# A change to a kernel

A Trainium2 kernel in raw Bass for eight cores. Each change is traced through the code before it is run; then its result is given, and at the end why.

## The inputs

From the reference program:

~~~python
kernel_name = 'mk_rec_standalone_d1_rec_r8_22a765'
~~~

The reference program's inputs, by name, type and shape, before any split over the cores:

~~~text
r_numeric_feats: float32 [1024, 13]
r_user_input: int32 [1024]
r_item_input: int32 [1024]
r_categorical_feats: int32 [1024, 26]
L0_rec_user_emb: float32 [12500, 64]
L0_rec_item_emb: float32 [12500, 64]
L0_rec_cat_tables: float32 [26, 1250, 64]
L0_rec_num_W: float32 [13, 64]
L0_rec_num_b: float32 [13, 64]
L0_rec_Wc: float32 [4, 2624, 2624]
L0_rec_bc: float32 [4, 2624]
L0_rec_W0: float32 [2624, 1024]
L0_rec_b0: float32 [1024]
L0_rec_Wh: float32 [3, 1024, 1024]
L0_rec_bh: float32 [3, 1024]
L0_rec_Wf: float32 [3648, 1]
L0_rec_bf: float32 [1]
~~~

## The kernel

This version passes the check below. Parts that the changes do not touch are left out, as marked.

~~~python
import concourse.bass as bass
from concourse import mybir
from contextlib import ExitStack
P = 128
CORES = 8
BATCH = 1024
EMB, N_NUM, N_CAT, VOCAB, N_ROWS = 64, 13, 26, 1250, 12500
D = (2 + N_NUM + N_CAT) * EMB
MLP = 1024
NF = N_CAT + 2
FULL = D // P
HALF = D - FULL * P
HT = MLP // P
NUM0, CAT0 = 2 * EMB, (2 + N_NUM) * EMB
NUM_TILES = (CAT0 - NUM0 + P - 1) // P
L3_COLS = D + 2
SLOT = 2640
RAW, HEADS = 7, 4
BANK = 512
BLOCK = 32
# ... lines 21 to 27 stand in the diff
X0_GROUPS = [(0, 4), (4, 8), (8, 12), (12, 14)]
X_GROUPS = [(4 * q, 4 * q + 4) for q in range(5)] + [(20, 21)]
# ... lines 30 to 45 stand in the diff
        c0, c1 = self.spans[t]
        return self.at[c1] - self.at[c0]
    def pieces(self, t):
        n, w = len(self.tiles[t]), self.width(t)
        if n > 1 and t in self.cuts:
            return [(j * w, (j + 1) * w) for j in range(n)]
        if t in self.cuts:
# ... lines 53 to 60 stand in the diff
ALL_ROWS, H_ROWS = list(range(0, D, P)), list(range(0, MLP, P))
NUM_ORDER = singles(NUM_ROWS[:5]) + [[(NUM_ROWS[6], 6)], [(NUM_ROWS[5], 5)]]
X_ORDER = singles(ALL_ROWS[:19]) + [[(ALL_ROWS[20], 20)], [(ALL_ROWS[19], 19)]]
UP = singles(LOOKED_UP)
# ... lines 65 to 72 stand in the diff
    Phase("N0", ("wc", 0), "num", CROSS, 0, NUM_ORDER, half=5, cuts={6: TWOS}),
    Phase("L0", ("wc", 0), "x0", CROSS, 0, UP, cuts={13: TWOS}),
    Phase("Ma", ("w0", 0), "x0", [BANK], DENSE_BANK, UP_FIVES),
    Phase("Mb", ("w0", 0), "x0", [BANK], DENSE_BANK, UP_FIVES, col0=BANK),
    Phase("L1", ("wc", 1), "x1", CROSS, 0, X_ORDER, half=19, cuts={20: TWOS}),
    Phase("H0a", ("wh", 0), "h0", [BANK], DENSE_BANK, H_FOURS),
    Phase("H0b", ("wh", 0), "h0", [BANK], DENSE_BANK, H_FOURS, col0=BANK),
# ... lines 80 to 93 stand in the diff
        if (_name, _t) in INSIDE:
            TILES += [(PH[INSIDE[(_name, _t)]], _k) for _k in range(PH[INSIDE[(_name, _t)]].n_tiles)]
# ... lines 96 to 104 stand in the diff
    BIAS_ROW0[_name] = _row
    _row += _n
N_BIAS_ROWS = _row
L1_AT, L2_AT, H_AT = 0, 32, 64
N_HB = 8
HB = {"H0a": 0, "H0b": 1, "H1a": 2, "H1b": 3, "H2a": 4, "H2b": 5, "wf": 6}
# ... lines 111 to 147 stand in the diff
def groups_of(kind):
    return X0_GROUPS if kind in ("x0", "y") else H_GROUPS if kind[0] == "h" else X_GROUPS
def group_holding(kind, pos):
# ... lines 151 to 155 left out
def chunk_done(name, c):
    for i, (ph, t) in enumerate(TILES):
        if ph.name == name and ph.closes(t) and ph.spans[t][0] <= c < ph.spans[t][1]:
            return PE_BEFORE[i] + c - ph.spans[t][0] + 1
def build(nc, stream, table, small_in, fold, out):
    f32, f32r, i32 = mybir.dt.float32, mybir.dt.float32r, mybir.dt.int32
    ALU, ACT = mybir.AluOpType, mybir.ActivationFunctionType
    bias_dram = nc.dram_tensor("bias_parts", (2, N_BIAS_ROWS * P), f32, kind="Internal").ap()
    n_up = len(LOOKED_UP)
    with ExitStack() as ctx:
        def sb(name, shape, dt=f32):
            return ctx.enter_context(nc.sbuf_tensor(name, shape, dt))
        def sem(name):
            return ctx.enter_context(nc.semaphore(name))
        raw = sb("raw", [P, RAW, SLOT])
        w_lo = nc.alloc_sbuf_tensor_at("w_lo", [P, RAW, SLOT], f32r, offset=nc.sbuf_base - RAW * SLOT * 4)
# ... lines 172 to 178 stand in the diff
        small = sb("small", [P, SMALL_COLS])
        def part_of(name):
# ... lines 181 to 187 stand in the diff
        y_tmp = wfh[:, 0:BANK]
        wfc, ident = part_of("wfc"), part_of("ident")
        num_fold, feat = h[0:N_NUM + 1, 0:N_NUM * EMB], h[0:N_NUM + 1, N_NUM * EMB:N_NUM * EMB + P]
        bias, bias_hi, bias_lo = part_of("bias"), sb("bias_hi", [P, P], f32r), sb("bias_lo", [P, P], f32r)
        rows = sb("rows", [P, BANK], f32r)
# ... lines 193 to 199 stand in the diff
        s_f_hi, s_f, s_f_scaled = sem("s_f_hi"), sem("s_f"), sem("s_f_scaled")
        s_v_hi, s_v = sem("s_v_hi"), sem("s_v")
        s_bias_split, s_bias_out = sem("s_bias_split"), sem("s_bias_out")
        s_fw_bias, s_l3_bias, s_rows = sem("s_fw_bias"), sem("s_l3_bias"), sem("s_rows")
        s_sel, s_one = sem("s_sel"), sem("s_one")
        s_spread, s_wfh = sem("s_spread"), sem("s_wfh")
        s_num_mm, s_num = sem("s_num_mm"), sem("s_num")
        s_gather = [sem(f"s_gather{q}") for q in range(len(N_GATHERS))]
        s_raw = [sem(f"s_raw{r}") for r in range(RAW)]
        s_load = {(i, n): sem(f"s_load{i}_{n}") for i in IN_LOADS
                  for n in range(len(TILES[i][0].transfers(TILES[i][1])))}
        s_hi, s_lo, s_pe = sem("s_hi"), sem("s_lo"), sem("s_pe")
        kinds = ("x0", "x1", "h0", "x2", "h1", "h2")
# ... lines 213 to 219 stand in the diff
        s_chain = sem("s_chain")
        block = ctx.enter_context(nc.Block())
        def slot(buf, i, a, b, where=slice(0, P)):
            return buf[where, i % buf.shape[1], a:b]
        def loaded(i, piece):
            if i in IN_LOADS:
                return s_load[(i, piece)], 16
            return s_raw[i % RAW], 16 * len([j for j in range(i % RAW, i + 1, RAW) if j not in IN_LOADS])
# ... lines 228 to 230 left out
        def _(sp):
            sp.dma_start(small[:], small_in).then_inc(s_small, 16)
            for i, (ph, t) in enumerate(TILES):
                if i == SP_BIAS_OUT:
                    sp.wait_ge(s_bias_split, 2)
# ... lines 236 to 238 left out
                if i == SP_FW_BIAS:
                    sp.wait_ge(s_bias_out, 32)
                    for name, fw, n in (("M", fw_dense, MLP), ("L0", fw_cross, D)):
                        r0 = BIAS_ROW0[name] * P
                        sp.dma_start(fw[FW_ROWS:P, 0:n].bitcast(f32), bias_dram[:, r0:r0 + n]).then_inc(s_fw_bias, 16)
                if i == SP_ROWS:
                    for name, p0, n, w in (("L1", L1_AT, N_CROSS, XB), ("L2", L2_AT, N_CROSS, XB), ("H", H_AT, N_HB, BANK)):
                        r0 = BIAS_ROW0[name] * P
                        for part_no in range(2):
                            sp.dma_start(rows[p0 + part_no * n:p0 + (part_no + 1) * n, 0:w].bitcast(f32),
                                         bias_dram[part_no, r0:r0 + n * w].rearrange("(c k) -> c k", k=w)
                                         ).then_inc(s_rows, 16)
# ... lines 251 to 259 stand in the diff
            sp.wait_ge(s_res, 1)
            sp.dma_start(out.rearrange("p c -> c p"), res[:]).then_inc(s_stored, 16)
            sp.wait_ge(s_stored, 16)
        @block.gpsimd
        def _(pool):
            pool.wait_ge(s_idx_ok, 1)
            def gather(q, j, at):
                nc.gpsimd.indirect_dma_start(
                    out=x0[:, at:at + EMB], out_offset=None, in_=table,
                    in_offset=bass.IndirectOffsetOnAxis(ap=idx_ok[:, j:j + 1], axis=0)).then_inc(s_gather[q], 16)
# ... lines 270 to 273 left out
            pool.wait_ge(s_relu, RELU_NO["Mb"])
            for q, (a, b) in enumerate(X0_GROUPS):
                if q > 0:
                    pool.wait_ge(s_rest["y"], q)
                heads, rests = (s["x0"][:, a:b, :].rearrange("p t c -> p (t c)") for s in (st_hi, st_lo))
                nc.gpsimd.tensor_tensor(y_tmp[:, 0:(b - a) * P], heads, rests, ALU.add).then_inc(s_y_sum, 1)
# ... lines 280 to 283 left out
        def _(act):
# ... lines 285 to 288 left out
            def split_heads(kind, q):
# ... lines 290 to 296 left out
                    ins.then_inc(s_y, 1)
                    act.wait_ge(s_y, q + 1)
                else:
# ... lines 300 to 305 stand in the diff
            act.wait_ge(s_small, 16)
            f_heads()
            for i, (ph, t) in enumerate(TILES):
                at = (ph.name, t)
                if at == BIAS_HEADS:
                    nc.scalar.copy(bias_hi[0:N_BIAS_ROWS], bias[0:N_BIAS_ROWS]).then_inc(s_bias_split, 1)
                if at == V_SPLIT:
                    nc.scalar.copy(v[:], v_raw).then_inc(s_v_hi, 1)
                if at == NUM_OUT:
                    act.wait_ge(s_num_mm, 2)
                    nc.scalar.copy(x0[:, NUM0:NUM0 + 416], ps[:, DENSE_BANK, 0:416]).then_inc(s_num, 1)
                if at in FW_HEADS:
                    for c in range(PH[FW_HEADS[at]].n_chunks):
# ... lines 319 to 324 stand in the diff
                    act.wait_ge(s_pe, chunk_done(name, 0))
                    nc.scalar.activation(h[:, col0:col0 + BANK], ps[:, DENSE_BANK, :], ACT.Relu).then_inc(s_relu, 1)
                for kind, q in SPLITS.get(at, []):
                    split_heads(kind, q)
                if at == SCALE_F:
                    act.wait_ge(s_f_scaled, 1)
                    f_heads()
                if at in SPREAD_OUT:
                    c = SPREAD_OUT[at]
# ... lines 334 to 346 stand in the diff
        def _(dve):
            n_chain = [0]
            def link(ins):
# ... lines 350 to 352 left out
            def f_rests(times):
                dve.wait_ge(s_f_hi, times)
                nc.vector.tensor_tensor(f_blocks[:, :, 1, :], f_raw, f_blocks[:, :, 0, :], ALU.subtract
                                        ).then_inc(s_f, 1)
            def split_rests(kind, q):
                a, b = groups_of(kind)[q]
                z = ps[:, TURN_BANK, 0:(b - a) * P] if kind != "y" else y_tmp[:, 0:(b - a) * P]
                heads, rests = (s[stationary(kind)][:, a:b, :].rearrange("p t c -> p (t c)") for s in (st_hi, st_lo))
                dve.wait_ge(s_head[kind], q + 1)
                nc.vector.tensor_tensor(rests, z, heads, ALU.subtract).then_inc(s_rest[kind], 1)
            def x_read_out(layer, c):
                a, b = PH[layer].at[c], PH[layer].at[c + 1]
                z = ps[:, c, 0:b - a]
                dve.wait_ge(s_pe, chunk_done(layer, c))
                if layer == "L0":
                    dve.wait_ge(s_num, 2)
                if c == N_CROSS - 1 and layer != "L2":
# ... lines 370 to 391 stand in the diff
            n, wrap, at_row = (idx_f[:, k] for k in range(3))
            link(nc.vector.tensor_copy(n, idx))
            link(nc.vector.scalar_tensor_tensor(wrap, n, 0.0, size, ALU.is_lt, ALU.mult))
# ... lines 395 to 398 left out
            for i, (ph, t) in enumerate(TILES):
                at = (ph.name, t)
                if at == BIAS_RESTS:
# ... lines 402 to 404 left out
                    nc.vector.tensor_copy(sel[:], marks.unsqueeze(2).to_broadcast([P, N_HB, P])).then_inc(s_sel, 1)
                if at == V_SPLIT:
                    dve.wait_ge(s_v_hi, 1)
                    v_rest = v[3 * BLOCK:FW_ROWS]
                    nc.vector.tensor_tensor(v_rest, v_raw[3 * BLOCK:FW_ROWS], v_rest, ALU.subtract).then_inc(s_v, 1)
                if at == NUM_OUT:
                    dve.wait_ge(s_num_mm, 2)
                    nc.vector.tensor_copy(x0[:, NUM0 + 416:CAT0], ps[:, TURN_BANK, 0:416]).then_inc(s_num, 1)
                if at in FW_RESTS:
                    for c in range(PH[FW_RESTS[at]].n_chunks):
                        z, kept = fw_chunk(FW_RESTS[at], c)
                        block2 = slice(2 * BLOCK, 3 * BLOCK)
                        dve.wait_ge(s_fw_hi, FW_NO[FW_RESTS[at]] + c + 1)
                        nc.vector.tensor_tensor(kept[block2], z[block2], kept[block2], ALU.subtract).then_inc(s_fw, 1)
                if at in X_OUT:
                    for c in range(N_CROSS):
                        x_read_out(X_OUT[at], c)
                for kind, q in SPLITS.get(at, []):
                    split_rests(kind, q)
                if at == SCALE_F:
                    nc.vector.tensor_tensor(f_raw, f_raw, f_wf.unsqueeze(2).to_broadcast(
                        [P, NUM_TILES, BLOCK]), ALU.mult).then_inc(s_f_scaled, 1)
# ... lines 427 to 443 stand in the diff
                a, b = groups_of(kind)[q]
                before = IN_TURN.index((kind, q)) - 1
                if before < 0:
                    pe.wait_ge(s_num, 2)
                    pe.wait_ge(s_small, 16)
                elif (kind, q) == ("x0", 1):
                    pe.wait_ge(s_fw, FW_NO["NM"] + 2)
                else:
                    pe.wait_ge(s_rest[IN_TURN[before][0]], IN_TURN[before][1] + 1)
                if kind == "x0":
                    pe.wait_ge(s_gather[q], 16 * N_GATHERS[q])
                elif kind[0] == "x":
                    pe.wait_ge(s_x, X_DONE["L0" if kind == "x1" else "L1"] + chunk_reaching(b - 1))
                else:
                    pe.wait_ge(s_relu, 2 * int(kind[1]) + q + 1)
                src = {"x0": x0, "x1": x, "x2": x}.get(kind, h)
                for j, pos in enumerate(range(a, b)):
                    col = LOOKED_UP[pos] if kind == "x0" else pos * P
                    mm = nc.tensor.transpose(ps[:, TURN_BANK, j * P:(j + 1) * P], src[:, col:col + P], ident)
                mm.then_inc(s_turned[kind], 1)
# ... lines 464 to 468 left out
            def operands(ph):
                if ph.source == "num":
                    return f_blocks[:].rearrange("p t b c -> p t (b c)"), None
                return st_hi[stationary(ph.source)], st_lo[stationary(ph.source)]
# ... lines 473 to 479 left out
            def in_second_half(ph, t, c):
                return t == ph.half and c >= ph.n_chunks // 2
            def product(i, c, st, pos, moving, off, start=False, stop=False):
                ph, t = TILES[i]
                a, n = off + ph.at[c], ph.chunks[c]
                where = slice(0, P)
                if t == ph.half:
                    where = slice(HALF, P) if in_second_half(ph, t, c) else slice(0, HALF)
                    a -= ph.at[ph.n_chunks // 2] if in_second_half(ph, t, c) else 0
                return nc.tensor.matmul(ps[:, ph.bank0 + c, 0:n], st[where, pos, :], moving[where, a:a + n],
                                        start=start, stop=stop, skip_group_check=ph.name in ("L1", "L2"))
            def piece_with(i, c, off):
                ph, t = TILES[i]
                a = off + ph.at[c] - (ph.at[ph.n_chunks // 2] if in_second_half(ph, t, c) else 0)
                return PIECES_BEFORE[i] + 1 + [n for n, (_, b) in enumerate(ph.pieces(t)) if a < b][0]
            def rest_products(i):
                ph, t = TILES[i]
                hi = operands(ph)[0]
                slabs = slabs_of(ph, t)
                for j, (pos, off) in enumerate(slabs):
                    for c in chunks_of(ph, t):
# ... lines 501 to 506 stand in the diff
                    pe.wait_ge(s_fold, 16)
                    for c in range(2):
                        nc.tensor.matmul(ps[:, DENSE_BANK + c, 0:416], feat, num_fold[:, c * 416:(c + 1) * 416],
# ... lines 510 to 512 left out
                if at in SPREAD_PE:
                    c = SPREAD_PE[at]
                    pe.wait_ge(s_relu, RELU_NO["H0b"])
                    if c > 0:
                        pe.wait_ge(s_wfh, c)
# ... lines 518 to 520 left out
                num = ph.source == "num"
                hi, lo = operands(ph)
                heads = w_hi[:, i % HEADS]
                opens = t == 0
                chunks, slabs = chunks_of(ph, t), slabs_of(ph, t)
                first = opens
                if opens and ph.name in ("L1", "L2"):
                    pe.wait_ge(s_sel, 1)
                    pe.wait_ge(s_rows, 96)
                    for c in range(N_CROSS):
                        pe.wait_ge(s_x, X_DONE["L0" if ph.name == "L1" else "L1"] + c + 1)
                        bias_rows(ph, c, L1_AT if ph.name == "L1" else L2_AT, N_CROSS, c, False)
                    first = False
                if opens and ph.source[0] == "h":
                    pe.wait_ge(s_sel, 1)
                    pe.wait_ge(s_rows, 96)
                    if ph.name == "H0a":
                        pe.wait_ge(s_relu, RELU_NO["Mb"])
                    elif ph.name == "H0b":
# ... lines 540 to 547 stand in the diff
                    first = False
                if opens and ph.name == "NM":
                    pe.wait_ge(s_num, 2)
                    pe.wait_ge(s_rest["x0"], 1)
                if opens and ph.name in ("Ma", "Mb"):
                    pe.wait_ge(s_v, 1)
                    pe.wait_ge(s_fw_bias, 32)
                    if ph.name == "Ma":
                        pe.wait_ge(s_fw, FW_NO["NM"] + 2)
                    if ph.name == "Mb":
# ... lines 558 to 577 stand in the diff
                    steps = [(c, j) for c in chunks for j in range(len(slabs))]
                    if ph.spans[t] != (0, ph.n_chunks):
                        steps = [(c, j) for j in range(len(slabs)) for c in chunks]
                    for c, j in steps:
                        pos, off = slabs[j]
                        pe.wait_ge(s_lo, piece_with(i, c, off))
# ... lines 584 to 586 left out
                        mm = product(i, c, hi, pos, w_lo[:, i % RAW], off, stop=(j == len(slabs) - 1))
                        if j == len(slabs) - 1:
                            mm.then_inc(s_pe, 1)
                    continue
                for j, (pos, off) in enumerate(slabs):
                    for c in chunks:
# ... lines 593 to 612 stand in the diff
    import concourse.bacc as bacc
    from concourse.bass_utils import run_bass_kernel_spmd as run
    v = {k.replace("L0_rec_", "").replace("r_", "", 1) if k.startswith("r_") else k.replace("L0_rec_", ""):
         np.asarray(a) for k, a in inputs.items()}
    f4 = np.float32
    wf = v["Wf"][:, 0]
    w3t = np.zeros((1, D, L3_COLS), f4)
    w3t[0, :, :D] = v["Wc"][3].T
    w3t[0, :, D] = v["bc"][3]
    weights = {"wc": v["Wc"], "w0": v["W0"][None], "wh": v["Wh"], "w3t": w3t}
    blocks = []
# ... lines 624 to 630 stand in the diff
            tile[:HALF] = w[row:row + HALF, ph.col0:ph.col0 + split]
            tile[HALF:, :ph.cols - split] = w[row:row + HALF, ph.col0 + split:ph.col0 + ph.cols]
        else:
            tile = np.concatenate([w[row:row + P, ph.col0 + ph.at[c0]:ph.col0 + ph.at[c1]] for row, _ in ph.tiles[t]],
                                  axis=1)
        blocks += [tile[:, a:b].reshape(-1) for a, b in ph.transfers(t)]
    stream = np.concatenate(blocks)
    bias = np.zeros((N_BIAS_ROWS, P), f4)
    def place(name, b, shift=0):
        at = BIAS_ROW0[name] * P + shift
# ... lines 641 to 644 left out
    at = PH["L1"].at
# ... lines 646 to 650 left out
    marks = np.zeros((P, N_HB), f4)
# ... lines 652 to 656 left out
        fold[j, j * EMB:(j + 1) * EMB] = v["num_W"][j]
    fold[N_NUM] = v["num_b"].reshape(-1)
    feats = np.concatenate([v["numeric_feats"].T, np.ones((1, BATCH), f4)])
# ... lines 660 to 665 stand in the diff
    for j in range(N_NUM):
        f_in[j * EMB:(j + 1) * EMB, j] = v["num_W"][j]
    f_in[:n_rows, N_NUM] = v["num_b"].reshape(-1)
    f_scale[:n_rows] = wf[NUM0:CAT0]
    f_in[n_rows:], f_scale[n_rows:] = f_in[n_rows - HALF:n_rows], f_scale[n_rows - HALF:n_rows]
    f_in = f_in.reshape(NUM_TILES, P, BLOCK).transpose(1, 0, 2).reshape(P, NUM_TILES * BLOCK)
    f_scale = f_scale.reshape(NUM_TILES, P).T
    idx = np.concatenate([v["categorical_feats"], v["user_input"][:, None], v["item_input"][:, None]], axis=1)
    size = np.array([VOCAB] * N_CAT + [N_ROWS] * 2, f4)
    base = np.array([VOCAB * j for j in range(N_CAT)] + [N_CAT * VOCAB, N_CAT * VOCAB + N_ROWS], f4)
    idx_cst = np.ascontiguousarray(np.broadcast_to(np.stack([size, size - 1, base]), (P, 3, NF)))
    table = np.concatenate([v["cat_tables"].reshape(-1, EMB), v["user_emb"], v["item_emb"]])
# ... lines 678 to 680 left out
    fixed = {"idx_c": idx_cst.reshape(P, 3 * NF), "f": f_in, "bias": bias_cols, "ident": np.eye(P, dtype=f4),
             "marks": marks, "wfc": wf_col, "f_wf": f_scale}
    maps = []
# ... lines 684 to 690 stand in the diff
                     "fold": np.concatenate([fold, feats[:, mine]], axis=1)})
    nc = bacc.Bacc("TRN2", target_bir_lowering=False, num_devices=CORES)
# ... lines 693 to 698 left out
~~~

## The check

Each version is built for the chip and then run in the instruction-level simulator with its race detector on. The run must end, and the outputs must be finite and agree with the reference within bounds. A version can fail by a data race, a semaphore race, a deadlock, NaN or inf, wrong values, a read of memory that it has not written, or a refusal by the build. The simulator fills memory that was never written with NaN and refuses most reads of bytes that still belong to an earlier tile. The race detector takes semaphore waits and drains, with what follows from them, as order. Queue order serves between TensorE's matmuls and transposes, except in the row-tile case below; on another engine it does not order a compute instruction's write after an earlier compute instruction's read, whatever the distance. It also counts as data races, when nothing orders them, two engines on one PSUM bank and 32-partition quadrant, reads included; two matmuls from different row tiles of one tiling mode into one bank and quadrant; and two Pool instructions in which different Q7 cores both read or both write the same 16 partitions, the cores being counted from each operand's start partition. A wait on an engine's compute instruction covers its earlier compute instructions. Most reads of SBUF or PSUM bytes last written under another tensor's name are refused, padding included.

## Change 1, to the kernel above

~~~diff
--- before.py
+++ after.py
@@ -21,7 +21,7 @@
 FW_ROWS = P - 2
 DENSE_BANK, TURN_BANK = 6, 7
 CROSS = [438, 438, 436, 438, 438, 436]
-CROSS_L3 = [438, 438, 438, 438, 438, 436]
+CROSS_L3 = [512, 512, 512, 512, 404, 174]
 N_CROSS = 6
 XB = 438
 LOOKED_UP = [0] + list(range(CAT0, D, P))
@@ -30,16 +30,19 @@
 H_GROUPS = [(0, 4), (4, 8)]
 N_GATHERS = [8, 8, 8, 4]
 class Phase:
-    def __init__(self, name, weight, source, chunks, bank0, tiles, col0=0, half=None, spans=(), cuts=None, loads=None):
+    def __init__(self, name, weight, source, chunks, bank0, tiles, col0=0, half=None, spans=(), cuts=None, loads=None, stays_open=False):
         self.name, self.weight, self.source, self.chunks, self.bank0 = name, weight, source, chunks, bank0
         self.cols, self.col0, self.tiles, self.half = sum(chunks), col0, tiles, half
         self.at = [sum(chunks[:c]) for c in range(len(chunks) + 1)]
         self.n_tiles, self.n_chunks = len(tiles), len(chunks)
         self.spans = [(0, len(chunks))] * (len(tiles) - len(spans)) + list(spans)
         self.first_closing = len(tiles) - max(1, len(spans))
-        self.cuts, self.loads = cuts or {}, loads or {}
+        self.cuts, self.loads, self.stays_open = cuts or {}, loads or {}, stays_open
+        self.direct = ()
     def closes(self, t):
-        return t >= self.first_closing
+        return t >= self.first_closing and not self.stays_open
+    def size(self, t):
+        return len(self.tiles[t]) * self.width(t)
     def width(self, t):
         if t == self.half:
             return self.at[self.n_chunks // 2]
@@ -53,8 +56,24 @@
             ends = [self.at[c] for c in self.cuts[t]]
             return list(zip([0] + ends[:-1], ends))
         return [(0, n * w)]
+    def splits(self, t):
+        return [] if t in self.direct else self.pieces(t)
     def transfers(self, t):
-        return self.pieces(t) if t in self.loads else [(0, len(self.tiles[t]) * self.width(t))]
+        return self.pieces(t) if t in self.loads else [(0, self.size(t))]
+class FoldBlock(Phase):
+    def __init__(self, chunk, bank, direct=False, cuts=None):
+        slabs = [(row, pos) for pos, row in enumerate(NUM_ROWS)]
+        super().__init__(f"N3_{chunk}", ("w3t", 0), "num", [CROSS_L3[chunk]], bank, [slabs[:3], slabs[6:] + slabs[3:6]],
+                         col0=sum(CROSS_L3[:chunk]), cuts=cuts)
+        self.chunk, self.half_cols = chunk, (self.cols + 3) // 4 * 2
+        self.direct = (0, 1) if direct else ()
+    def offset(self, t, j):
+        return j * self.cols if t == 0 else 0 if j == 0 else self.half_cols + (j - 1) * self.cols
+    def size(self, t):
+        return self.offset(t, len(self.tiles[t]))
+    def pieces(self, t):
+        ends = [self.offset(t, j) for j in self.cuts.get(t, [len(self.tiles[t])])]
+        return list(zip([0] + ends[:-1], ends))
 def singles(rows, first=0):
     return [[(row, first + k)] for k, row in enumerate(rows)]
 NUM_ROWS = list(range(NUM0, CAT0, P))
@@ -65,8 +84,6 @@
 UP_FIVES = [[s for (s,) in UP[a:b]] for a, b in ((0, 5), (5, 10), (10, 14))]
 H_FOURS = [[s for (s,) in singles(H_ROWS)[a:b]] for a, b in H_GROUPS]
 NUM_PAIRS = [[(NUM_ROWS[k], k), (NUM_ROWS[k + 1], k + 1)] for k in (0, 2, 4)]
-L3_LAST = [s for (s,) in UP[-3:]]
-L3_SPANS = [(0, 2), (2, 4), (4, 5), (5, 6)]
 TWOS = [2, 4, 6]
 PHASES = [
     Phase("NM", ("w0", 0), "num", [BANK, BANK], DENSE_BANK, NUM_PAIRS[:2] + [[(NUM_ROWS[6], 6)], NUM_PAIRS[2]], half=2),
@@ -80,14 +97,14 @@
     Phase("L2", ("wc", 2), "x2", CROSS, 0, X_ORDER, half=19, cuts={20: TWOS}),
     Phase("H1a", ("wh", 1), "h1", [BANK], DENSE_BANK, H_FOURS),
     Phase("H1b", ("wh", 1), "h1", [BANK], DENSE_BANK, H_FOURS, col0=BANK),
-    Phase("N3", ("w3t", 0), "num", CROSS_L3, 0, NUM_ORDER, half=5, cuts={6: TWOS}),
     Phase("H2a", ("wh", 2), "h2", [BANK], DENSE_BANK, H_FOURS),
     Phase("H2b", ("wh", 2), "h2", [BANK], DENSE_BANK, H_FOURS, col0=BANK),
-    Phase("L3", ("w3t", 0), "y", CROSS_L3, 0, UP[:-3] + [L3_LAST] * 4, spans=L3_SPANS,
-          cuts={10: TWOS, 11: 0, 12: 0, 13: 0, 14: 0}, loads={11, 12, 13, 14})]
+    Phase("L3", ("w3t", 0), "y", CROSS_L3, 0, UP, stays_open=True),
+    FoldBlock(0, TURN_BANK), FoldBlock(1, DENSE_BANK), FoldBlock(2, TURN_BANK), FoldBlock(3, 0),
+    FoldBlock(4, DENSE_BANK, cuts={1: [2, 4]}), FoldBlock(5, 1, direct=True)]
 PH = {ph.name: ph for ph in PHASES}
-INSIDE = {("L1", 7): "Mb", ("L2", 7): "H0b", ("N3", 2): "H1b", ("L3", 3): "H2b"}
-ORDER = ["N0", "NM", "L0", "Ma", "L1", "H0a", "L2", "H1a", "N3", "H2a", "L3"]
+INSIDE = {("L1", 7): "Mb", ("L3", 8): "H2a", ("L3", 10): "H2b"}
+ORDER = ["N0", "NM", "L0", "Ma", "L1", "H0a", "H0b", "L2", "H1a", "H1b", "L3"] + [f"N3_{c}" for c in range(N_CROSS)]
 TILES = []
 for _name in ORDER:
     for _t in range(PH[_name].n_tiles):
@@ -96,9 +113,9 @@
         TILES.append((PH[_name], _t))
 PIECES_BEFORE, PE_BEFORE, AT_STREAM = [0], [0], [0]
 for _ph, _t in TILES:
-    PIECES_BEFORE.append(PIECES_BEFORE[-1] + len(_ph.pieces(_t)))
+    PIECES_BEFORE.append(PIECES_BEFORE[-1] + len(_ph.splits(_t)))
     PE_BEFORE.append(PE_BEFORE[-1] + (_ph.spans[_t][1] - _ph.spans[_t][0] if _ph.closes(_t) else 1))
-    AT_STREAM.append(AT_STREAM[-1] + P * len(_ph.tiles[_t]) * _ph.width(_t))
+    AT_STREAM.append(AT_STREAM[-1] + P * _ph.size(_t))
 IN_LOADS = [i for i, (_ph, _t) in enumerate(TILES) if len(_ph.transfers(_t)) > 1]
 BIAS_ROW0, _row = {}, 0
 for _name, _n in (("M", 8), ("L0", 21), ("L3", 21), ("L1", 21), ("L2", 21), ("H", 24), ("wf", 8)):
@@ -111,37 +128,41 @@
 TURNS = {("N0", 6): [("x0", 0)], ("L0", 2): [("x0", 1)], ("L0", 5): [("x0", 2)], ("L0", 8): [("x0", 3)],
          ("Ma", 2): [("x1", 0)], ("L1", 1): [("x1", 1)], ("L1", 3): [("x1", 2)], ("L1", 5): [("x1", 3)],
          ("Mb", 0): [("x1", 4)], ("L1", 8): [("x1", 5)], ("L1", 10): [("h0", 0)], ("L1", 12): [("h0", 1)],
-         ("L2", 0): [("x2", 0)], ("L2", 2): [("x2", 1)], ("L2", 4): [("x2", 2)], ("L2", 6): [("x2", 3)],
-         ("H0b", 0): [("x2", 4)], ("L2", 8): [("x2", 5)], ("L2", 11): [("h1", 0)], ("L2", 13): [("h1", 1)],
-         ("N3", 3): [("h2", 0)], ("N3", 5): [("h2", 1)]}
+         ("H0b", 0): [("x2", 0)], ("L2", 0): [("x2", 1)], ("L2", 2): [("x2", 2)], ("L2", 4): [("x2", 3)],
+         ("L2", 6): [("x2", 4)], ("L2", 8): [("x2", 5)], ("L2", 11): [("h1", 0)], ("L2", 13): [("h1", 1)],
+         ("L3", 3): [("h2", 0)], ("L3", 5): [("h2", 1)]}
 PLACES = [(ph.name, t) for ph, t in TILES]
 def later(at, n):
     return PLACES[PLACES.index(at) + n]
-SPLIT_AFTER = {("N0", 6): 1, ("Ma", 2): 1, ("L1", 1): 1, ("L2", 0): 0, ("L2", 2): 1}
+SPLIT_AFTER = {("N0", 6): 1, ("Ma", 2): 1, ("L1", 1): 1, ("H0b", 0): 1, ("L2", 0): 1}
 SPLITS = {later(at, SPLIT_AFTER.get(at, 2)): groups for at, groups in TURNS.items()}
 SPLITS.update({("L1", 15): [("y", 0)], ("L1", 17): [("y", 1)], ("L1", 19): [("y", 2)], ("L2", 9): [("y", 3)]})
 IN_TURN = [g for ph, t in TILES for g in TURNS.get((ph.name, t), [])]
-X_OUT = {("Ma", 2): "L0", ("L2", 0): "L1", ("N3", 0): "L2"}
+X_OUT = {("Ma", 2): "L0", ("H0a", 1): "L1", ("H1a", 1): "L2"}
 X_DONE = {"L0": 0, "L1": N_CROSS, "L2": 2 * N_CROSS}
-RELU_OUT = {("L1", 1): "Ma", ("L1", 8): "Mb", ("L2", 1): "H0a", ("L2", 8): "H0b", ("H1b", 0): "H1a", ("N3", 3): "H1b"}
+RELU_OUT = {("L1", 1): "Ma", ("L1", 8): "Mb", ("H0b", 1): "H0a", ("L2", 1): "H0b", ("H1b", 1): "H1a", ("L3", 1): "H1b"}
 RELU_NO = {"Ma": 1, "Mb": 2, "H0a": 3, "H0b": 4, "H1a": 5, "H1b": 6}
-BANK_AFTER = {"Mb": 1, "H1b": 5, "H2a": 6}
-LOGIT_OUT = {("L3", 2): [6], ("L3", 6): [7], ("L3", 14): [0, 1]}
-LOGIT_AT_END = [2, 3, 4, 5]
-FW_HEADS = {("NM", 1): "N0", ("L0", 1): "NM", ("H2a", 1): "N3"}
-FW_RESTS = {("NM", 2): "N0", ("L0", 1): "NM", ("H2a", 1): "N3"}
-FW_NO = {"N0": 0, "NM": 6, "N3": 8}
-LATE_RESTS, AFTER_LATE_RESTS = ("H2a", 1), ("L3", 0)
+BANK_AFTER = {"Mb": 1, "H1b": 5}
+FW_ORDER = [0, 1, 2, 3, 5, 4]
+LOGITS = ["H2a", "H2b"] + FW_ORDER
+LOGIT_OUT = {("L3", 10): ["H2a"], ("L3", 12): ["H2b"], ("N3_2", 0): [0], ("N3_3", 0): [1], "end": [2, 3, 5, 4]}
+FW_HEADS = {("NM", 1): "N0", ("L0", 1): "NM"}
+FW_RESTS = {("NM", 2): "N0", ("L0", 1): "NM"}
+FW_NO = {"N0": 0, "NM": 6}
+FW_PLAIN = {("N3_1", 1): [0], ("N3_2", 1): [1], ("N3_3", 1): [2], "end": [3, 5, 4]}
+V_FW = {("N3_1", 1): 0, ("N3_2", 1): 1, ("N3_3", 1): 2}
+LATE_RESTS = ("N3_4", 1)
+V_ROWS = 2 * BLOCK + 1
 NUM_PE, NUM_OUT = ("N0", 1), ("N0", 3)
 BIAS_HEADS, BIAS_RESTS, V_SPLIT = ("N0", 0), ("N0", 0), ("N0", 2)
 SCALE_F = ("L2", 16)
 SPREAD_PE = {("L2", 12): 0, ("L2", 15): 1}
 SPREAD_OUT = {("L2", 14): 0, ("L2", 17): 1}
-ONES_X = ("N3", 1)
-SP_BIAS_OUT, SP_FW_BIAS, SP_ROWS, SP_L3_BIAS = 12, 18, 20, 86
+ONES_X, FW_ZEROS = ("L3", 2), ("L3", 9)
+SP_BIAS_OUT, SP_FW_BIAS, SP_ROWS, SP_L3_BIAS = 12, 18, 20, PLACES.index(("L3", 9))
 SMALL_AT, _col = {}, 0
 for _name, _n in (("idx", NF), ("idx_c", 3 * NF), ("f", NUM_TILES * BLOCK), ("bias", P), ("ident", P), ("v", P),
-                  ("marks", N_HB), ("wfc", len(LOOKED_UP)), ("f_wf", NUM_TILES)):
+                  ("v_plain", P), ("marks", N_HB), ("wfc", len(LOOKED_UP)), ("f_wf", NUM_TILES)):
     SMALL_AT[_name] = (_col, _col + _n)
     _col += _n
 SMALL_COLS = _col
@@ -172,7 +193,9 @@
         w_hi = sb("w_hi", [P, HEADS, SLOT], f32r)
         x0, x = sb("x0", [P, D]), sb("x", [P, D + HALF])
         h = sb("h", [P, MLP])
-        st_hi = {"x0": sb("x0T_hi", [P, n_up, P], f32r), "x": sb("xT_hi", [P, FULL + 1, P], f32r),
+        xT_hi = sb("xT_hi", [P, FULL + 1, P], f32r)
+        fw_plain = nc.alloc_sbuf_tensor_at("fw_plain", [P, (FULL + 1) * P], f32, offset=nc.sbuf_base - (FULL + 1) * P * 4)
+        st_hi = {"x0": sb("x0T_hi", [P, n_up, P], f32r), "x": xT_hi,
                  "h": sb("hT_hi", [P, HT, P], f32r)}
         st_lo = {"x0": sb("x0T_lo", [P, n_up, P], f32r), "x": sb("xT_lo", [P, FULL + 1, P], f32r),
                  "h": sb("hT_lo", [P, HT, P], f32r)}
@@ -181,7 +204,7 @@
             return small[:, SMALL_AT[name][0]:SMALL_AT[name][1]]
         f_raw = part_of("f").rearrange("p (t c) -> p t c", c=BLOCK)
         f_blocks = sb("f_blocks", [P, NUM_TILES, 4, BLOCK], f32r)
-        f_wf, v_raw, v = part_of("f_wf"), part_of("v"), sb("v", [P, P], f32r)
+        f_wf, v_raw, v_plain, v = part_of("f_wf"), part_of("v"), part_of("v_plain"), sb("v", [P, P], f32r)
         fw_dense = st_hi["h"][:].rearrange("p t c -> p (t c)")
         fw_cross = st_hi["x"][:].rearrange("p t c -> p (t c)")
         wfh = sb("wfh", [P, MLP])
@@ -193,7 +216,7 @@
         marks, sel = part_of("marks"), sb("sel", [P, N_HB, P], f32r)
         idx, idx_ok = part_of("idx").bitcast(i32), sb("idx_ok", [P, NF], i32)
         idx_c, idx_f = part_of("idx_c").rearrange("p (k n) -> p k n", k=3), sb("idx_f", [P, 3, NF])
-        part, res = sb("part", [P, 8]), sb("res", [1, P])
+        part, res = sb("part", [P, len(LOGITS)]), sb("res", [1, P])
         one, warm = sb("one", [1, 1]), sb("warm", [1, 1])
         ps = ctx.enter_context(nc.psum_tensor("ps", [P, 8, BANK], f32))
         s_small, s_fold, s_idx_ok = sem("s_small"), sem("s_fold"), sem("s_idx_ok")
@@ -213,7 +236,8 @@
         s_turned = {k: sem(f"s_turned_{k}") for k in kinds}
         s_head = {k: sem(f"s_head_{k}") for k in kinds + ("y",)}
         s_rest = {k: sem(f"s_rest_{k}") for k in kinds + ("y",)}
-        s_fw_hi, s_fw = sem("s_fw_hi"), sem("s_fw")
+        s_fw_hi, s_fw, s_fw_plain, s_z = sem("s_fw_hi"), sem("s_fw"), sem("s_fw_plain"), sem("s_z")
+        s_direct, s_fw_zeros = sem("s_direct"), sem("s_fw_zeros")
         s_x, s_relu = sem("s_x"), sem("s_relu")
         s_y_sum, s_y = sem("s_y_sum"), sem("s_y")
         s_part, s_logit, s_res, s_stored = sem("s_part"), sem("s_logit"), sem("s_res"), sem("s_stored")
@@ -251,9 +275,10 @@
                 if i >= RAW:
                     sp.wait_ge(s_pe, pe_after(i - RAW))
                 if i == SP_L3_BIAS:
-                    r0 = BIAS_ROW0["L3"] * P
-                    sp.dma_start(fw_cross[FW_ROWS:P, 0:L3_COLS].bitcast(f32), bias_dram[:, r0:r0 + L3_COLS]
-                                 ).then_inc(s_l3_bias, 16)
+                    r0, n = BIAS_ROW0["L3"], BIAS_ROW0["L1"] - BIAS_ROW0["L3"]
+                    sp.dma_start(fw_plain[V_ROWS - 1:V_ROWS].rearrange("o (r c) -> o r c", c=P),
+                                 small_in[r0:r0 + n, SMALL_AT["bias"][0]:SMALL_AT["bias"][1]].rearrange(
+                                     "(o r) c -> o r c", o=1)).then_inc(s_l3_bias, 16)
                 for n, (a, b) in enumerate(ph.transfers(t)):
                     src = stream[AT_STREAM[i] + P * a:AT_STREAM[i] + P * b].rearrange("(p c) -> p c", p=P)
                     sp.dma_start(slot(raw, i, a, b), src).then_inc(loaded(i, n)[0], 16)
@@ -300,6 +325,12 @@
                     z = ps[:, TURN_BANK, 0:(b - a) * P]
                     act.wait_ge(s_turned[kind], q + 1)
                 nc.scalar.copy(st_hi[stationary(kind)][:, a:b, :].rearrange("p t c -> p (t c)"), z).then_inc(s_head[kind], 1)
+            def fw_copy(c):
+                ph = PH[f"N3_{c}"]
+                n = BLOCK if ph.direct else 2 * BLOCK
+                act.wait_ge(*((s_direct, 1) if ph.direct else (s_pe, chunk_done(ph.name, 0))))
+                nc.scalar.copy(fw_plain[0:n, ph.col0:ph.col0 + ph.cols], ps[0:n, ph.bank0, 0:ph.cols]
+                               ).then_inc(s_fw_plain, 1)
             act.dma_start(h[0:N_NUM + 1, 0:N_NUM * EMB + P], fold).then_inc(s_fold, 16)
             act.wait_ge(s_one, 1)
             nc.scalar.activation(warm[:], one[:], ACT.Sigmoid)
@@ -319,6 +350,8 @@
                         z, kept = fw_chunk(FW_HEADS[at], c)
                         act.wait_ge(s_pe, chunk_done(FW_HEADS[at], c))
                         nc.scalar.copy(kept[0:FW_ROWS], z[0:FW_ROWS]).then_inc(s_fw_hi, 1)
+                for c in FW_PLAIN.get(at, []):
+                    fw_copy(c)
                 if at in RELU_OUT:
                     name = RELU_OUT[at]
                     col0 = PH[name].col0
@@ -334,13 +367,14 @@
                     act.wait_ge(s_rest["y"], len(X0_GROUPS))
                     act.wait_ge(s_spread, c + 1)
                     nc.scalar.copy(wfh[:, c * BANK:(c + 1) * BANK], ps[:, DENSE_BANK, :]).then_inc(s_wfh, 1)
-                if i >= HEADS:
+                if i >= HEADS and ph.splits(t):
                     act.wait_ge(s_pe, pe_after(i - HEADS))
-                n_loaded = 0
-                for n, (a, b) in enumerate(ph.pieces(t)):
+                for n, (a, b) in enumerate(ph.splits(t)):
                     if n == 0 or i in IN_LOADS:
                         act.wait_ge(*loaded(i, n))
                     nc.scalar.copy(slot(w_hi, i, a, b), slot(raw, i, a, b)).then_inc(s_hi, 1)
+            for c in FW_PLAIN["end"]:
+                fw_copy(c)
             act.wait_ge(s_logit, 1)
             nc.scalar.activation(res[:], ps[0:1, TURN_BANK, 0:P], ACT.Sigmoid).then_inc(s_res, 1)
         @block.vector
@@ -370,22 +404,24 @@
                     nc.vector.scalar_tensor_tensor(x[:, D:D + HALF], z[:, b - a - HALF:], 1.0, x0[:, D - HALF:D],
                                                    ALU.add, ALU.mult)
                 nc.vector.scalar_tensor_tensor(x[:, a:b], z, 1.0, x0[:, a:b], ALU.add, ALU.mult).then_inc(s_x, 1)
-            def dense_logit(name):
-                ph = PH[name]
-                w = wfh[:, ph.col0:ph.col0 + BANK]
-                k = N_CROSS + ph.col0 // BANK
-                dve.wait_ge(s_wfh, 2)
-                dve.wait_ge(s_pe, chunk_done(name, 0))
-                nc.vector.scalar_tensor_tensor(w, ps[:, DENSE_BANK, :], 0.0, w, ALU.max, ALU.mult,
-                                               accum_out=part[:, k:k + 1]).then_inc(s_part, 1)
-            def cross_logit(c):
-                ph = PH["L3"]
-                a, b = ph.at[c], ph.at[c + 1]
-                if c == 0:
-                    dve.wait_ge(s_x, 3 * N_CROSS)
-                dve.wait_ge(s_pe, chunk_done("L3", c))
-                nc.vector.scalar_tensor_tensor(x[:, a:b], ps[:, c, 0:b - a], 1.0, x[:, a:b],
-                                               ALU.mult, ALU.mult, accum_out=part[:, c:c + 1]).then_inc(s_part, 1)
+            def logit(part_of_row):
+                k = LOGITS.index(part_of_row)
+                total = part[:, k:k + 1]
+                if part_of_row in ("H2a", "H2b"):
+                    ph = PH[part_of_row]
+                    dve.wait_ge(s_wfh, 2)
+                    dve.wait_ge(s_pe, chunk_done(ph.name, 0))
+                    w = wfh[:, ph.col0:ph.col0 + BANK]
+                    nc.vector.scalar_tensor_tensor(w, ps[:, DENSE_BANK, :], 0.0, w, ALU.max, ALU.mult, accum_out=total
+                                                   ).then_inc(s_part, 1)
+                else:
+                    c = part_of_row
+                    a, b = PH["L3"].at[c], PH["L3"].at[c + 1]
+                    if k == 2:
+                        dve.wait_ge(s_x, 3 * N_CROSS)
+                    dve.wait_ge(s_z, FW_ORDER.index(c) + 1)
+                    nc.vector.scalar_tensor_tensor(x[:, a:b], ps[:, c, 0:b - a], 1.0, x[:, a:b], ALU.mult, ALU.mult,
+                                                   accum_out=total).then_inc(s_part, 1)
             nc.vector.memset(one[:], 1.0).then_inc(s_one, 1)
             dve.wait_ge(s_small, 16)
             size, top, base = (idx_c[:, k] for k in range(3))
@@ -427,17 +463,17 @@
                     f_rests(2)
                 if at == ONES_X:
                     nc.vector.memset(x[:, D:L3_COLS], 1.0)
-                for c in LOGIT_OUT.get(at, []):
-                    if c >= N_CROSS:
-                        dense_logit("H2a" if c == N_CROSS else "H2b")
-                    else:
-                        cross_logit(c)
-                for n, (a, b) in enumerate(ph.pieces(t)):
+                if at == FW_ZEROS:
+                    last = PH[f"N3_{N_CROSS - 1}"]
+                    nc.vector.memset(fw_plain[BLOCK:2 * BLOCK, last.col0:last.col0 + last.cols], 0.0).then_inc(s_fw_zeros, 1)
+                for part_of_row in LOGIT_OUT.get(at, []):
+                    logit(part_of_row)
+                for n, (a, b) in enumerate(ph.splits(t)):
                     dve.wait_ge(s_hi, PIECES_BEFORE[i] + n + 1)
                     nc.vector.tensor_tensor(slot(w_lo, i, a, b), slot(raw, i, a, b), slot(w_hi, i, a, b),
                                             ALU.subtract).then_inc(s_lo, 1)
-            for c in LOGIT_AT_END:
-                cross_logit(c)
+            for part_of_row in LOGIT_OUT["end"]:
+                logit(part_of_row)
         @block.tensor
         def _(pe):
             def transposes(kind, q):
@@ -501,6 +537,47 @@
                         pe.wait_ge(s_lo, piece_with(i, c, off))
                         mm = product(i, c, hi, pos, w_lo[:, i % RAW], off, stop=ph.closes(t) and j == len(slabs) - 1)
                 mm.then_inc(s_pe, 1)
+            def fold_products(i, moving, ready, piece0):
+                ph, t = TILES[i]
+                st = operands(ph)[0]
+                z = ps[:, ph.bank0]
+                for j, (_, pos) in enumerate(ph.tiles[t]):
+                    a = ph.offset(t, j)
+                    pe.wait_ge(ready, piece0 + 1 + [n for n, (_, b) in enumerate(ph.pieces(t)) if a < b][0])
+                    if t == 1 and j == 0:
+                        w = ph.half_cols
+                        nc.tensor.matmul(z[:, 0:w], st[0:HALF, pos, :], moving[0:HALF, a:a + w], start=False, stop=False)
+                        mm = nc.tensor.matmul(z[:, w:ph.cols], st[HALF:P, pos, :], moving[HALF:P, a:a + ph.cols - w],
+                                              start=False, stop=False)
+                    else:
+                        mm = nc.tensor.matmul(z[:, 0:ph.cols], st[:, pos, :], moving[:, a:a + ph.cols],
+                                              start=(t == 0 and j == 0 and ready is s_hi),
+                                              stop=(t == 1 and j == len(ph.tiles[t]) - 1 and ready is s_lo))
+                return mm
+            def fold_rests(i):
+                fold_products(i, w_lo[:, i % RAW], s_lo, PIECES_BEFORE[i]).then_inc(s_pe, 1)
+            def fold_directly(i):
+                ph, t = TILES[i]
+                z, w = ps[0:BLOCK, ph.bank0], ph.half_cols
+                pe.wait_ge(*loaded(i, 0))
+                for j, (_, pos) in enumerate(ph.tiles[t]):
+                    a = ph.offset(t, j)
+                    if t == 1 and j == 0:
+                        nc.tensor.matmul(z[:, 0:w], f_raw[0:HALF, pos, :], raw[0:HALF, i % RAW, a:a + w],
+                                         start=False, stop=False)
+                        nc.tensor.matmul(z[:, w:ph.cols], f_raw[HALF:P, pos, :], raw[HALF:P, i % RAW, a:a + ph.cols - w],
+                                         start=False, stop=False)
+                    else:
+                        last = t == 1 and j == len(ph.tiles[t]) - 1
+                        mm = nc.tensor.matmul(z[:, 0:ph.cols], f_raw[:, pos, :], raw[:, i % RAW, a:a + ph.cols],
+                                              start=(t == 0 and j == 0), stop=last)
+                        if last:
+                            mm.then_inc(s_direct, 1)
+            def v_fw(c):
+                ph = PH[f"N3_{c}"]
+                pe.wait_ge(s_fw_plain, FW_ORDER.index(c) + 1)
+                nc.tensor.matmul(ps[:, c, 0:ph.cols], v_plain[0:V_ROWS], fw_plain[0:V_ROWS, ph.col0:ph.col0 + ph.cols],
+                                 start=False, stop=True).then_inc(s_z, 1)
             for i, (ph, t) in enumerate(TILES):
                 at = (ph.name, t)
                 if at == NUM_PE:
@@ -540,8 +617,10 @@
                         pe.wait_ge(s_relu, RELU_NO["H0a"])
                     elif ph.name == "H1a":
                         pe.wait_ge(s_wfh, 2)
+                    elif ph.name == "H2a":
+                        pe.wait_ge(s_relu, RELU_NO["H1b"])
                     elif ph.name == "H2b":
-                        pe.wait_ge(s_part, 1)
+                        pe.wait_ge(s_part, LOGITS.index("H2a") + 1)
                     else:
                         pe.wait_ge(s_relu, BANK_AFTER[ph.name])
                     bias_rows(ph, 0, H_AT, N_HB, HB[ph.name], True)
@@ -558,20 +637,37 @@
                         pe.wait_ge(s_relu, BANK_AFTER["Mb"])
                     nc.tensor.matmul(ps[:, DENSE_BANK, :], v[:], fw_dense[:, ph.col0:ph.col0 + BANK], start=True, stop=False)
                     first = False
-                if at == ("L0", ph.n_tiles - 1) or (opens and ph.name == "L3"):
+                if at == ("L0", ph.n_tiles - 1):
                     pe.wait_ge(s_v, 1)
-                    if ph.name == "L0":
-                        pe.wait_ge(s_fw_bias, 32)
+                    pe.wait_ge(s_fw_bias, 32)
+                    for c in range(N_CROSS):
+                        nc.tensor.matmul(ps[:, c, 0:ph.chunks[c]], v[:], fw_cross[:, ph.at[c]:ph.at[c + 1]],
+                                         start=False, stop=False)
+                    first = False
+                if isinstance(ph, FoldBlock):
+                    if opens and ph.bank0 < N_CROSS:
+                        pe.wait_ge(s_part, LOGITS.index(ph.bank0) + 1)
+                    elif opens and ph.chunk == 0:
+                        pe.wait_ge(s_rest["h2"], len(H_GROUPS))
+                    elif opens and ph.chunk == 1:
+                        pe.wait_ge(s_part, LOGITS.index("H2b") + 1)
+                    elif opens:
+                        pe.wait_ge(s_fw_plain, max(k + 1 for k, c in enumerate(FW_ORDER[:ph.chunk])
+                                                   if PH[f"N3_{c}"].bank0 == ph.bank0))
+                    if at in V_FW:
+                        if V_FW[at] == 0:
+                            pe.wait_ge(s_l3_bias, 16)
+                        v_fw(V_FW[at])
+                    if t in ph.direct:
+                        fold_directly(i)
                     else:
-                        pe.wait_ge(s_l3_bias, 16)
-                    for c in range(N_CROSS):
-                        if ph.name == "L3":
-                            pe.wait_ge(s_fw, FW_NO["N3"] + c + 1)
-                        nc.tensor.matmul(ps[:, c, 0:ph.chunks[c]], v[:], fw_cross[:, ph.at[c]:ph.at[c + 1]],
-                                         start=ph.name == "L3", stop=False)
-                    first = False
+                        pe.wait_ge(s_f, 2)
+                        fold_products(i, heads, s_hi, PIECES_BEFORE[i])
+                        if at != LATE_RESTS:
+                            fold_rests(i)
+                    continue
                 if num:
-                    pe.wait_ge(s_f, 2 if ph.name == "N3" else 1)
+                    pe.wait_ge(s_f, 1)
                 else:
                     pe.wait_ge(s_rest[ph.source], max(group_holding(ph.source, pos) for pos, _ in slabs) + 1)
                 if ph.closes(t) and ph.n_chunks > 1:
@@ -593,20 +689,22 @@
                         pe.wait_ge(s_hi, piece_with(i, c, off))
                         if first and j == 0 and ph.name == "L0":
                             pe.wait_ge(s_fw, FW_NO["N0"] + c + 1)
-                        if first and j == 0 and ph.name == "N3":
+                        if first and j == 0 and ph.name == "L3":
                             pe.wait_ge(s_x, X_DONE["L2"] + c + 1)
                         product(i, c, hi, pos, heads, off, start=(first and j == 0))
                     if lo is not None:
                         for c in chunks:
                             product(i, c, lo, pos, heads, off)
-                if at == AFTER_LATE_RESTS:
-                    rest_products(i - 1)
-                if at != LATE_RESTS:
-                    rest_products(i)
-            for k in list(range(N_CROSS, 8)) + list(range(N_CROSS)):
-                pe.wait_ge(s_part, k - N_CROSS + 1 if k >= N_CROSS else k + 3)
-                mm = nc.tensor.matmul(ps[0:1, TURN_BANK, 0:P], part[:, k:k + 1], ident, start=(k == N_CROSS),
-                                      stop=(k == N_CROSS - 1))
+                rest_products(i)
+            pe.wait_ge(s_fw_zeros, 1)
+            v_fw(3)
+            v_fw(5)
+            fold_rests(PLACES.index(LATE_RESTS))
+            v_fw(4)
+            for k in range(len(LOGITS)):
+                pe.wait_ge(s_part, k + 1)
+                mm = nc.tensor.matmul(ps[0:1, TURN_BANK, 0:P], part[:, k:k + 1], ident, start=(k == 0),
+                                      stop=(k == len(LOGITS) - 1))
             mm.then_inc(s_logit, 1)
 def kernel(**inputs):
     import numpy as np
@@ -624,7 +722,13 @@
     for ph, t in TILES:
         w = weights[ph.weight[0]][ph.weight[1]]
         c0, c1 = ph.spans[t]
-        if t == ph.half:
+        if isinstance(ph, FoldBlock) and t == 1:
+            row, n, c0 = ph.tiles[t][0][0], ph.half_cols, ph.col0
+            half = np.zeros((P, n), f4)
+            half[:HALF] = w[row:row + HALF, c0:c0 + n]
+            half[HALF:, :ph.cols - n] = w[row:row + HALF, c0 + n:c0 + ph.cols]
+            tile = np.concatenate([half] + [w[row:row + P, c0:c0 + ph.cols] for row, _ in ph.tiles[t][1:]], axis=1)
+        elif t == ph.half:
             row = ph.tiles[t][0][0]
             split = ph.at[ph.n_chunks // 2]
             tile = np.zeros((P, split), f4)
@@ -660,6 +764,9 @@
     v_in = np.zeros((4, BLOCK, BATCH), f4)
     v_in[:, :N_NUM + 1] = feats
     v_in = v_in.reshape(P, BATCH)
+    v_plain = v_in.copy()
+    v_plain[2 * BLOCK:] = 0
+    v_plain[V_ROWS - 1] = 1
     v_in[FW_ROWS:] = 1
     n_rows = N_NUM * EMB
     f_in, f_scale = np.zeros((NUM_TILES * P, BLOCK), f4), np.ones(NUM_TILES * P, f4)
@@ -684,7 +791,7 @@
     for core in range(CORES):
         mine = slice(core * P, (core + 1) * P)
         small = np.zeros((P, SMALL_COLS), f4)
-        own = {"idx": np.ascontiguousarray(idx[mine].astype(np.int32)).view(f4), "v": v_in[:, mine]}
+        own = {"idx": np.ascontiguousarray(idx[mine].astype(np.int32)).view(f4), "v": v_in[:, mine], "v_plain": v_plain[:, mine]}
         for name, a in {**fixed, **own}.items():
             small[:, SMALL_AT[name][0]:SMALL_AT[name][1]] = a
         maps.append({"stream": stream, "table": np.ascontiguousarray(table), "small_in": small,
~~~

### Trace

1. The diff, hunk by hunk.
 - `CROSS_L3` becomes [512, 512, 512, 512, 404, 174]. `Phase` gains `stays_open`, `direct`, `size`, `splits`; `FoldBlock` is new.
 - Phases: N3 becomes six blocks N3_0..N3_5 in banks 7, 6, 7, 0, 6, 1. L3 is 14 single tiles that stay open. H0b and H1b move into `ORDER`; H2a and H2b go inside L3.
 - Tables: `TURNS`, `X_OUT`, `RELU_OUT`, `LOGIT_OUT`, `FW_PLAIN`, `V_FW`, `LATE_RESTS`.
 - SBUF: `fw_plain` is an f32 alias of xT_hi; `v_plain` lies in `small`; `part` widens.
 - Semaphores: s_fw_plain, s_z, s_direct, s_fw_zeros.
 - SP: the L3 bias is loaded from `small_in`. ACT: `fw_copy`. DVE: `logit`, the zero memset. PE: `fold_products`, `fold_directly`, `v_fw`, the new tail. Host: tile packing and `v_plain`.

2. Widths. D = 41*64 = 2624, FULL = 20, HALF = 64. The sum 512*4+404+174 is 2626 = L3_COLS. at = [0,512,1024,1536,2048,2452,2626]. Each chunk fits a 512-word bank. An L3 single tile is 2626 ≤ SLOT 2640. fw_plain has 21*128 = 2688 columns, which covers 2626.

3. FoldBlock sizes. NUM_TILES = (960-128+127)//128 = 7. Tile 0 holds positions 0,1,2: 1536 columns. Tile 1 holds position 6, then 3,4,5. half_cols = (512+3)//4*2 = 256, so the size is 256+1536 = 1792. For 404: 407//4*2 = 202; for 174: 177//4*2 = 88. With 88, the second half takes 86 columns, as the host's `half[HALF:, :ph.cols - n]` does. Offsets j=1 at half_cols agree with the concatenation. `cuts={1:[2,4]}` gives ends offset(1,2) = 202+404 = 606 and offset(1,4) = 1414, the size. The PE lookup uses `a < b`: a = 0 and 202 go to piece 0, 606 and 1010 to piece 1. The slots and stream agree.

4. Counts for direct tiles. `splits` is empty for N3_5, so s_hi and s_lo add nothing. PE_BEFORE adds 1 for tile 0, and for tile 1 adds spans[1] - spans[0] = 1. Does PE increment s_pe in `fold_directly`? It does not; only s_direct, on the last product. N3_5 is the last in ORDER, and pe_after is asked for i - RAW or i - HEADS. Nothing lies after it in TILES, so its two missing increments are never awaited. `fw_copy(5)` awaits s_direct. N3_4 tile 1 delays its increment to the tail, yet ACT's N3_5 tiles have no splits, and SP needs only tiles seven earlier. No wait reaches these.

5. s_pe for L3: with `stays_open`, each tile adds 1 through rest_products. `mm.then_inc(s_pe, 1)` in rest_products stands for non-closing tiles, and chunk steps are skipped because closes is false. stop is false throughout, and `v_fw` supplies stop=True. For N3 blocks, first_closing = 1, so tile 1 closes: `chunk_done` is PE_BEFORE[i]+1. `fold_rests` increments once. These agree.

6. Bank use. L3 occupies banks 0..5. N3_3 uses bank 0 and N3_5 bank 1, opened after `s_part >= LOGITS.index(bank)+1`: bank 0 gives 3, bank 1 gives 4. LOGITS is [H2a,H2b,0,1,2,3,5,4]. LOGIT_OUT has 0 at ("N3_2",0) and 1 at ("N3_3",0) on DVE. Chunk 0 needs s_z ≥ 1, from v_fw(0) at ("N3_1",1) on PE, which needs s_fw_plain ≥ 1, from ACT at ("N3_1",1) before its splits; that copy needs s_pe after N3_0 tile 1, whose PE work is earlier.
 DVE at ("N3_2",0) waits for v_fw(0) before producing that tile's rests. PE reaches v_fw(0) at N3_1 tile 1, before N3_2. ACT's copy stands at N3_1 tile 1, before its heads. No cycle.
 At ("N3_3",0) DVE needs s_z ≥ 2, from v_fw(1) at ("N3_2",1); ACT's copy 1 is there too and needs N3_1 done. PE N3_3 opens with s_part ≥ 3, given at DVE N3_2,0. That closes.

7. The other openings. N3_2 bank 7: FW_ORDER[:2] with bank 7 is chunk 0, so s_fw_plain ≥ 1. N3_4, bank 6: FW_ORDER[:4] holds chunk 1, giving 2. N3_1 waits s_part ≥ 2 (H2b), given by DVE at ("L3",12). N3_0, bank 7, waits s_rest["h2"] ≥ 2. The transposes for h2 are at L3,3 and L3,5, so splits fall two places later. The last reader of bank 7 is that DVE subtraction; ACT's head read precedes it through s_head.
 The final logit uses bank 7: it starts after s_part ≥ 1 only. Bank 7 was read by ACT for chunk 2's copy, but v_fw(3) awaited s_fw_plain ≥ 4 on PE before. That orders it.

8. fw_plain aliasing xT_hi. Alias offset: `nc.sbuf_base - (FULL+1)*P*4`, immediately after xT_hi is created. 21*128*4 = 10752 bytes, a multiple of 32, so the address matches if sbuf_base is the allocation end, as `w_lo` uses it. Who reads last under xT_hi? stationary("y") is "x0": the line `s["x0"][:, a:b, :]` for the y sum shows st x0. So xT_hi is last read by L2 as x2. Writes to fw_plain start with FW_ZEROS at ("L3",9) on DVE, the bias DMA on SP, then fw_copy on ACT. SP at L3,9 has waited for s_pe of the tile seven earlier, which is past L2. DVE at L3,9 has waited s_hi, from ACT, which waited for pe_after four earlier; that is past L2 as well.

9. A read of unwritten or foreign bytes? v_fw reads `fw_plain[0:65, cols]`: rows 0–63 by fw_copy (64 rows; chunk 5 gets 32 rows plus zeros in 32–63), row 64 by the bias DMA. The DMA writes n = 21 rows of 128, all 2688 columns of partition 64. All are f32 under fw_plain. The zeros cover columns 2452..2626. For chunks 0..4, the f_blocks stationary has 4*32 = 128 columns, so z rows 0–31 are heads and 32–63 the rests; both are copied. v_plain rows 0–63 repeat the features, with rows above zeroed and row 64 = 1. Correct sums follow: lo moving adds into both.

10. dtype legality. v_fw multiplies f32 by f32: plain. fold_directly uses f_raw (f32) and raw f32, both f32. It reads f_raw after SCALE_F at L2,16; is the DVE write ordered? PE has waited `s_f` ≥ 2 in N3_0, and f_rests(2) follows the scaling on DVE. The s_f wait covers the earlier DVE write.
 Row tiling: f_raw[0:64] against f_raw[64:128] write disjoint column ranges of bank 1 from two row tiles, into one bank and quadrant. Is that the collision the check names?

11. For the half tile, `moving[0:HALF]` and `moving[HALF:P]` are K=64 products at row positions 0 and 64. fold_products sends them back to back into `z[:, 0:w]` and `z[:, w:cols]`, the same bank. The Trainium skill's PSUM page states that different row tiles may not access one PSUM bank at the same time, and that software must synchronise. In the old code the half tile sent halves to different chunks: `in_second_half` chooses c ≥ n_chunks//2, hence different banks. Here t=1, j=0 puts rows 0–63 and 64–127 in bank 7 with no wait between the two matmuls. Nothing in the `if t == 1 and j == 0` branch orders them; the rests repeat this after a wait on s_lo only.

12. Does a wait intervene by chance? The first matmul carries no then_inc, and no engine sees its completion before the second is issued. Queue order serves between TensorE's matmuls and transposes, except between different row tiles of one tiling mode in one bank and quadrant. M = 128 writes all four quadrants, so both touch each quadrant. Every FoldBlock repeats it. The full-array matmuls around are in a different tiling mode; this pair is in the same 64-row mode.

13. Remaining places. The h2 transposes at L3 need s_relu 5 and 6, from RELU_OUT at H1b,1 and L3,1; both precede L3,3. ONES_X at L3,2 writes x[:, 2624:2626] before the logits. X_OUT for L2 sits at H1a,1, ahead of the L3 opening's s_x wait; L2's products are complete there. No earlier stop appears.

14. Forecast: the build should accept the operands and the waits form no cycle. The fault that occurs on every schedule is the pair of 64-row matmuls, from row tiles 0 and 64, into one bank and its quadrants in N3_0 tile 1, unordered. The race detector should report it as a PSUM bank conflict.

Verdict before the run: it fails with a data race (chance of passing: 10 in 100).

### Result

The version failed with a data race.

~~~text
PsumBankConflict: PSUM bank conflict (core 0): PE WRITE(ps) and the earlier PE WRITE(ps) both use PSUM bank 7, partitions 0-31, and nothing orders them: the earlier instruction is PE instruction #1717 and engine PE is only synchronized with PE instructions through #1674. PSUM collision: two Tensor Engine matmuls from different row tiles (stationary operands at SBUF partitions 0 and 64, tiling mode 64x128) write the same PSUM bank quadrant (partitions 0-127 and 0-127) without ordering. The PE array runs different row tiles of one tiling mode concurrently; on trn2 this is NRT error 1004 (PSUM_COLLISION) at 4 or more fp32 columns per matmul and silently wrong sums at 1-2 columns.
Prior Instruction I-4250 :  PE Matmult wait:S[s_hi]>=109 out=[dt.float32@ps_set+3584:[[4096, 128], [1, 256]]] in=[dt.float32r@w_hi_set:[[10560, 64], [1, 256]], dt.float32r@f_blocks_set+768:[[896, 64], [1, 128]]] start_tensor_calc=False stop_tensor_calc=False tile_size=(64, 128) tile_position=(0, 0) 
Current Instruction I-4251 :  PE Matmult out=[dt.float32@ps_set+3840:[[4096, 128], [1, 256]]] in=[dt.float32r@w_hi_set+675840:[[10560, 64], [1, 256]], dt.float32r@f_blocks_set+58112:[[896, 64], [1, 128]]] start_tensor_calc=False stop_tensor_calc=False tile_size=(64, 128) tile_position=(64, 0) 
~~~

## Trying a fix

Steps 10 to 12 name this fault: instructions I-4250 and I-4251, at row positions 0 and 64, both write bank 7 unordered. Each later half product, of heads, rests or `fold_directly`, must wait for the one before it, since rests return to row 0 in the same bank.

~~~diff
--- before.py
+++ after.py
@@ -238,5 +238,5 @@
         s_rest = {k: sem(f"s_rest_{k}") for k in kinds + ("y",)}
         s_fw_hi, s_fw, s_fw_plain, s_z = sem("s_fw_hi"), sem("s_fw"), sem("s_fw_plain"), sem("s_z")
-        s_direct, s_fw_zeros = sem("s_direct"), sem("s_fw_zeros")
+        s_direct, s_fw_zeros, s_half = sem("s_direct"), sem("s_fw_zeros"), sem("s_half")
         s_x, s_relu = sem("s_x"), sem("s_relu")
         s_y_sum, s_y = sem("s_y_sum"), sem("s_y")
@@ -538,4 +538,11 @@
                         mm = product(i, c, hi, pos, w_lo[:, i % RAW], off, stop=ph.closes(t) and j == len(slabs) - 1)
                 mm.then_inc(s_pe, 1)
+            n_half = [0]
+            def half_product(z_part, st_part, moving_part):
+                if n_half[0] > 0:
+                    pe.wait_ge(s_half, n_half[0])
+                ins = nc.tensor.matmul(z_part, st_part, moving_part, start=False, stop=False)
+                ins.then_inc(s_half, 1)
+                n_half[0] += 1
             def fold_products(i, moving, ready, piece0):
                 ph, t = TILES[i]
@@ -547,7 +554,6 @@
                     if t == 1 and j == 0:
                         w = ph.half_cols
-                        nc.tensor.matmul(z[:, 0:w], st[0:HALF, pos, :], moving[0:HALF, a:a + w], start=False, stop=False)
-                        mm = nc.tensor.matmul(z[:, w:ph.cols], st[HALF:P, pos, :], moving[HALF:P, a:a + ph.cols - w],
-                                              start=False, stop=False)
+                        half_product(z[:, 0:w], st[0:HALF, pos, :], moving[0:HALF, a:a + w])
+                        half_product(z[:, w:ph.cols], st[HALF:P, pos, :], moving[HALF:P, a:a + ph.cols - w])
                     else:
                         mm = nc.tensor.matmul(z[:, 0:ph.cols], st[:, pos, :], moving[:, a:a + ph.cols],
@@ -564,8 +570,6 @@
                     a = ph.offset(t, j)
                     if t == 1 and j == 0:
-                        nc.tensor.matmul(z[:, 0:w], f_raw[0:HALF, pos, :], raw[0:HALF, i % RAW, a:a + w],
-                                         start=False, stop=False)
-                        nc.tensor.matmul(z[:, w:ph.cols], f_raw[HALF:P, pos, :], raw[HALF:P, i % RAW, a:a + ph.cols - w],
-                                         start=False, stop=False)
+                        half_product(z[:, 0:w], f_raw[0:HALF, pos, :], raw[0:HALF, i % RAW, a:a + w])
+                        half_product(z[:, w:ph.cols], f_raw[HALF:P, pos, :], raw[HALF:P, i % RAW, a:a + ph.cols - w])
                     else:
                         last = t == 1 and j == len(ph.tiles[t]) - 1
~~~

Each half product raises `s_half` once, and the next waits for the running count in PE program order, the late rests of N3_4 included. That is 5 * 4 + 2 = 22 increments, each issued before its wait, so no cycle arises. Operands, offsets and `s_pe` counts stay unchanged. The added semaphore should fit. The remaining risk is a second fault later in the fold blocks or the tail, which the first run never reached. Chance of passing: 77 in 100.

The patched version passed the check.

The pass confirms that the version ends clean with a wait before each half product after the first; the patched version was not run on a chip. It cures the fault and keeps the half-row packing. The statement made with the patch, that "Each later half product" must wait, is too strong: between blocks in different banks, N3_0 and N3_1 for one, no wait is needed. No run tested the waits before the rests, or those in `fold_directly`, alone. Given up is the overlap within a pair.

## Why change 1 failed

The rule that decides the case is in the Trainium skill's PSUM page: different row tiles may not write one bank and quadrant at once, and software has to order them. Before the change, `product` sent one half to the chunks c < n_chunks // 2 and the other to c ≥ n_chunks // 2, hence to different banks. The hazard is real on the chip: the page measured error 1004 at 4 or more fp32 columns, and these products write 86 or more.

The trace in hindsight. Steps 10 to 12 decided it, and step 14 placed it in N3_0 tile 1, which the wait for `s_hi` in the message fits: 108 pieces come before that tile.

Step 12 says "Every FoldBlock repeats it": true of the half-row pair, but N3_5's `fold_directly` writes 32 partitions, so "M = 128 writes all four quadrants" does not hold there; it is quadrant 0 only, still a shared one.

Step 1 says that "`part` widens". That is false: `LOGITS` has 2 + 6 = 8 entries, so `part` keeps its 8 columns, and only their order changes. The verdict does not rest on it.

Step 4 ends with "No wait reaches these". That is false for N3_4 tile 1: `fw_copy(4)`, the last of `FW_PLAIN["end"]`, waits for `chunk_done("N3_4", 0)`, the count that `fold_rests` gives in the tail. The wait can be met, because PE issues those rests before `v_fw(4)`.

The patched version passed with the lines behind steps 4, 6, 7, 8 and 9 (counts, bank handover, the alias, the bias row) unchanged, so they raised no complaint in the simulator. Steps 7 and 13 rest partly on left-out lines around `split_heads` and the transposes.

To carry over. When a change lets matmuls from different row tiles of one tiling mode (here partitions 0-63 and 64-127) write one PSUM bank, disjoint columns included, check that they write different quadrants of it, or that a wait or an explicit drain separates them.
